# A change to a kernel

A Trainium2 kernel in Tile. Each change is traced through the code before it is run; then its result is given, and at the end why.

## The inputs

From the reference program:

~~~python
kernel_name = 'mk_seq_postln_d1_jaxref_r8_f17f9a'
_drawn_inputs = setup_inputs
def setup_inputs(seed: int=0):
    np.random.seed(seed)
    _w = jnp.asarray
    def _L0_attn_setup():
        import jax, jax.numpy as jnp
        import numpy as np
        H, KV, HD, HID = (32, 8, 128, 512)
        THETA, FACTOR, HI_FF, LO_FF, ORIG_MAX = (500000.0, 8.0, 4.0, 1.0, 1024)
        def _llama3_inv_freq():
            inv = 1.0 / THETA ** (np.arange(0, HD, 2, dtype=np.float64) / HD)
            wavelen = 2.0 * np.pi / inv
            low_wl = ORIG_MAX / LO_FF
            high_wl = ORIG_MAX / HI_FF
            smooth = (ORIG_MAX / wavelen - LO_FF) / (HI_FF - LO_FF)
            scaled = np.where(wavelen > low_wl, inv / FACTOR, inv)
            mid = (wavelen <= low_wl) & (wavelen >= high_wl)
            scaled = np.where(mid, (1 - smooth) * inv / FACTOR + smooth * inv, scaled)
            return scaled.astype(np.float32)
        def _rope_cos_sin(T):
            inv = _llama3_inv_freq()
            pos = np.arange(T, dtype=np.float32)
            freqs = pos[:, None] * inv[None, :]
            emb = np.concatenate([freqs, freqs], axis=-1)
            return (jnp.asarray(np.cos(emb)), jnp.asarray(np.sin(emb)))
        def _rotate_half(x):
            x1, x2 = jnp.split(x, 2, axis=-1)
            return jnp.concatenate([-x2, x1], axis=-1)
        key = jax.random.key(seed)
        ks = jax.random.split(key, 5)
        s = 1.0 / np.sqrt(HID)
        return {'x': jax.random.normal(ks[0], (1, 256, HID), jnp.float32), 'wq': jax.random.normal(ks[1], (HID, H * HD), jnp.float32) * s, 'wk': jax.random.normal(ks[2], (HID, KV * HD), jnp.float32) * s, 'wv': jax.random.normal(ks[3], (HID, KV * HD), jnp.float32) * s, 'wo': jax.random.normal(ks[4], (H * HD, HID), jnp.float32) * s}
    _L0_attn_in = _L0_attn_setup()
    def _L0_ffn_setup():
        import jax, jax.numpy as jnp
        import numpy as np
        RMS_EPS = 1e-05
        key = jax.random.key(seed)
        k1, k2, k3, k4 = jax.random.split(key, 4)
        B, S, H, I = (1, 256, 512, 1792)
        x = jax.random.normal(k1, (B, S, H), dtype=jnp.float32)
        ln_w = jnp.ones((H,), dtype=jnp.float32)
        gate_w = jax.random.normal(k2, (I, H), dtype=jnp.float32) * 0.02
        up_w = jax.random.normal(k3, (I, H), dtype=jnp.float32) * 0.02
        down_w = jax.random.normal(k4, (H, I), dtype=jnp.float32) * 0.02
        return {'x': x, 'ln_w': ln_w, 'gate_w': gate_w, 'up_w': up_w, 'down_w': down_w}
    _L0_ffn_in = _L0_ffn_setup()
    _d = {'L0_attn_x': _L0_attn_in['x'], 'L0_attn_wq': _L0_attn_in['wq'], 'L0_attn_wk': _L0_attn_in['wk'], 'L0_attn_wv': _L0_attn_in['wv'], 'L0_attn_wo': _L0_attn_in['wo'], 'L0_ffn_ln_w': _L0_ffn_in['ln_w'], 'L0_ffn_gate_w': _L0_ffn_in['gate_w'], 'L0_ffn_up_w': _L0_ffn_in['up_w'], 'L0_ffn_down_w': _L0_ffn_in['down_w']}
    _x0 = _d['L0_attn_x']
    _d['L0_attn_x'] = jax.random.normal(jax.random.fold_in(jax.random.key(seed), 1), (1, 1024, 512), dtype=_x0.dtype)
    del _x0
    return _d
def setup_inputs(seed=0):
    import zlib
    import numpy as np
    out = dict(_drawn_inputs(seed))
    spreads = {'L0_ffn_ln_w': (1.0, 0.2)}
    factors = {}
    for name, (base, spread) in spreads.items():
        noise = np.random.default_rng([zlib.crc32(name.encode()), seed]).standard_normal(out[name].shape)
        drawn = base * np.exp(spread * noise) if base else spread * noise
        out[name] = jnp.asarray(drawn.astype(out[name].dtype))
    for name, factor in factors.items():
        out[name] = (out[name] * factor).astype(out[name].dtype)
    return out
~~~

## The kernel

This version passes the check below.

~~~python
import math
from collections import deque
from contextlib import ExitStack
import concourse.bass as bass
import concourse.tile as tile
from concourse import mybir
from concourse._compat import with_exitstack
from concourse.masks import make_identity
F32 = mybir.dt.float32
BF16 = mybir.dt.bfloat16
AF = mybir.ActivationFunctionType
ALU = mybir.AluOpType
AX = mybir.AxisListType
PSUM = bass.MemoryType.PSUM
P = 128
T = 1024
HID = 512
OH = HID // 2
HEADS = 32
KV = 8
HD = 128
REP = HEADS // KV
INNER = 1792
NT = T // P
NC = HID // P
NI = INNER // P
W = 512
Q = 32
B = P // Q
VW = 2 * HD
EPS = 1e-5
MASKED = 3.0e38
ORDER = [7, 1, 5, 3, 4, 2, 6, 0]
REGION = 10
TURNED = 8
ISSUED = 12
LANDED = 3
NORMED = 4
STATISTICS = 1
FACTORS = 3
TURN = 0.5
COPY = 5
PAIR = 7
HEAVY = 33 + 36 + NT // 2 * PAIR
HELD = 1
KEPT = PAIR
FIRST = [6, 11, 16]
MOST = 2.5
STEP = 3.5
LAG = 7
LEAST = 2
@with_exitstack
def kernel_body(
    ctx: ExitStack,
    tc: tile.TileContext,
    x: bass.AP,
    x_t: bass.AP,
    wq: bass.AP,
    wk: bass.AP,
    wv: bass.AP,
    wo: bass.AP,
    ln_w: bass.AP,
    gate_t: bass.AP,
    up_t: bass.AP,
    down_t: bass.AP,
    rope_cos: bass.AP,
    rope_sin: bass.AP,
    out: bass.AP,
):
    nc = tc.nc
    scale = 1.0 / math.sqrt(HD)
    def pool(name, bufs, **kw):
        return ctx.enter_context(tc.tile_pool(name=name, bufs=bufs, **kw))
    const = pool("const", 1)
    small = pool("small", 6)
    wide = pool("wide", 1)
    qp = pool("qp", 2)
    wp = pool("wp", 12)
    cp = pool("cp", 11)
    ps_s = pool("ps_s", 2, space=PSUM)
    ps_m = pool("ps_m", 4, space=PSUM)
    def matmul(*args, **kw):
        tc.keep_in_program_order(nc.tensor.matmul(*args, **kw))
    def turn(dst, src):
        tc.keep_in_program_order(nc.tensor.transpose(dst, src, ident))
    def pair(name):
        return ps_s.tile([P, 2 * W], F32, tag="pair", name=name)
    def mbank(name):
        return ps_m.tile([P, W], F32, tag="mbank", name=name)
    def stat(tag, name):
        return small.tile([P, 1], F32, tag=tag, name=name)
    def rows(name):
        return wp.tile([P, W], F32, tag="w", name=name)
    def piece(name):
        return cp.tile([P, T], F32, tag="c", name=name)
    x_in, sums, res = x, [], [None] * NT
    for k in range(NT // 2):
        t = const.tile([P, 7, OH], F32, tag=f"sums{k}", name=f"sums{k}")
        sums.append(t)
        for n in range(2):
            flat = t[:, 2 * n : 2 * n + 2, :].rearrange("p n f -> p (n f)")
            res[ORDER[2 * k + n]] = flat
    ident = const.tile([P, P], F32, tag="ident", name="ident")
    make_identity(nc, ident)
    eps = const.tile([P, 2], F32, tag="eps", name="eps")
    nc.gpsimd.memset(eps[:, 0:1], EPS)
    nc.gpsimd.memset(eps[:, 1:2], EPS * EPS)
    lnw = const.tile([P, NC], F32, tag="lnw", name="lnw")
    mvs = const.tile([P, NT, 2], F32, tag="mvs", name="mvs")
    rs = const.tile([P, 2, NT], F32, tag="rs", name="rs")
    def statistics(i, mv, name):
        parts = small.tile([P, 6], F32, tag="bn", name=f"{name}_bn{i}")
        nc.vector.bn_stats(parts, res[i])
        nc.vector.bn_aggr(mv, parts)
    with ExitStack() as att:
        ap = att.enter_context(tc.tile_pool(name="ap", bufs=2))
        xy = att.enter_context(tc.tile_pool(name="xy", bufs=1))
        mask = xy.tile([P, T], BF16, tag="mask", name="mask")
        nc.gpsimd.memset(mask, 0.0)
        for h in range(REP):
            nc.gpsimd.affine_select(
                mask[h * Q : (h + 1) * Q, T - Q :],
                mask[h * Q : (h + 1) * Q, T - Q :],
                pattern=[[-1, Q]],
                base=0,
                channel_multiplier=1,
                compare_op=ALU.is_ge,
                fill=MASKED,
            )
        xT = wide.tile([P, NC, T], F32, tag="wide", name="xT")
        cos, sin = piece("cos"), piece("sin")
        wvs, wks, wqs, wos = {}, {}, {}, {}
        def load_wv(m):
            t = piece(f"wv{m}").rearrange("p (c f) -> p c f", c=NC)
            src = wv[:, m * VW : (m + 1) * VW]
            nc.sync.dma_start(t, src.rearrange("(c p) f -> p c f", p=P))
            wvs[m] = t
        def load_wk(g):
            t = ap.tile([P, NC, HD], F32, tag="wk", name=f"wk{g}")
            src = wk[:, g * HD : (g + 1) * HD]
            nc.sync.dma_start(t, src.rearrange("(c p) f -> p c f", p=P))
            nc.gpsimd.tensor_scalar(t, t, -scale, 1.0, ALU.mult, ALU.mult)
            wks[g] = t
        def load_wq(n):
            if n >= HEADS:
                return
            t = rows(f"wq{n}").rearrange("p (c f) -> p c f", c=NC)
            src = wq[:, n * HD : (n + 1) * HD]
            nc.sync.dma_start(t, src.rearrange("(c p) f -> p c f", p=P))
            wqs[n] = t
        def load_wo(g):
            blocks = {}
            for r in range(2):
                for c in range(2):
                    t = rows(f"wo{g}_{r}{c}").rearrange("p (h f) -> p h f", h=2)
                    h0 = (g * REP + 2 * r) * HD
                    src = wo[h0 : h0 + 2 * HD, c * OH : (c + 1) * OH]
                    nc.sync.dma_start(t, src.rearrange("(h p) f -> p h f", p=P))
                    blocks[r, c] = t
            b11, b12, b21, b22 = (blocks[k] for k in ((0, 0), (0, 1), (1, 0), (1, 1)))
            if g == KV - 1:
                wos[g] = b11, b12, b21, b22
                return
            u1, u2, u4 = (
                rows(f"{n}_{g}").rearrange("p (h f) -> p h f", h=2)
                for n in ("u1", "u2", "u4")
            )
            u3 = b12
            nc.gpsimd.tensor_tensor(u1, b12, b11, ALU.subtract)
            nc.gpsimd.tensor_tensor(u3, b22, b12, ALU.subtract)
            nc.gpsimd.tensor_tensor(u2, b22, u1, ALU.subtract)
            nc.gpsimd.tensor_tensor(u4, b21, u2, ALU.subtract)
            wos[g] = (b11, b21, b22), (u1, u2, u3, u4)
        def load_x(k):
            for n in range(2):
                i = ORDER[2 * k + n]
                to = sums[k][:, 2:4, :] if n else sums[k][:, 1:7:5, :]
                src = x_in[i * P : (i + 1) * P, :]
                nc.sync.dma_start(to, src.rearrange("p (n f) -> p n f", n=2))
            a1, _, _, a5, a6, a7, a3 = (sums[k][:, n, :] for n in range(7))
            nc.gpsimd.memset(a1, 0.0)
            nc.gpsimd.memset(sums[k][:, 4:6, :], 0.0)
            nc.gpsimd.tensor_tensor(a3, a3, a5, ALU.subtract)
        load_wk(0)
        for h in range(2):
            ts = slice(h * W, (h + 1) * W)
            for c in range(NC):
                queue_of = nc.scalar if (c + h) % 2 == 0 else nc.sync
                queue_of.dma_start(xT[:, c, ts], x_t[c * P : (c + 1) * P, ts])
            if h == 0:
                nc.scalar.dma_start(cos, rope_cos)
                nc.sync.dma_start(sin, rope_sin)
        for n in range(REP):
            load_wq(n)
        load_wv(0)
        load_wk(1)
        load_wo(0)
        for k in range(NT // 2):
            load_x(k)
        nc.sync.dma_start(lnw, ln_w.rearrange("(c p) -> p c", p=P))
        kTs, qTs, vs = {}, {}, {}
        def values(m, j):
            if j % 4 == 0:
                vs[m, j // 4] = piece(f"v{m}_{j // 4}").rearrange("p (j f) -> p j f", j=4)
            pv = mbank(f"v_ps{m}_{j}")[:, :VW]
            for c in range(NC):
                matmul(
                    pv,
                    lhsT=xT[:, c, j * P : (j + 1) * P],
                    rhs=wvs[m][:, c, :],
                    start=(c == 0),
                    stop=(c == NC - 1),
                )
                if c == NC - 1:
                    nc.scalar.copy(vs[m, j // 4][:, j % 4, :], pv)
                yield VW / W
        def project(dst, w, h, name):
            ts = slice(h * W, (h + 1) * W)
            ps = mbank(f"{name}_ps{h}")
            for c in range(NC):
                matmul(
                    ps,
                    lhsT=w[:, c, :],
                    rhs=xT[:, c, ts],
                    start=(c == 0),
                    stop=(c == NC - 1),
                )
                if c < NC - 1:
                    yield 1
            b = ap.tile([P, W], F32, tag="rope_b", name=f"{name}_b{h}")
            shape = "p (n q) -> p n q"
            def like(t):
                return t.rearrange(shape, q=Q) if len(dst.shape) == 3 else t
            nc.vector.tensor_tensor(dst, like(ps), like(cos[:, ts]), ALU.mult)
            nc.vector.tensor_tensor(b[:64, :], ps[64:, :], sin[64:, ts], ALU.mult)
            nc.vector.tensor_tensor(b[64:, :], ps[:64, :], sin[:64, ts], ALU.mult)
            nc.gpsimd.tensor_tensor(dst, dst, like(b), ALU.add)
            yield 1
        def project_keys(g, h):
            if h == 0:
                kTs[g] = piece(f"kT{g}")
            yield from project(kTs[g][:, h * W : (h + 1) * W], wks[g], h, f"k{g}")
        def project_queries(g, head, h):
            if head == 0 and h == 1:
                qTs[g] = qp.tile([P, T // Q, REP, Q], F32, tag="q", name=f"qT{g}")
            if h == 0:
                load_wq(g * REP + head + 4)
            n = W // Q
            dst = qTs[g][:, h * n : (h + 1) * n, head, :]
            yield from project(dst, wqs[g * REP + head], h, f"q{g}_{head}")
        def projections(g):
            keys = [(NC, project_keys(g, h)) for h in range(2)]
            return keys + [(NC, project_queries(g, a, 1)) for a in range(REP)]
        def some_values(m, js):
            return [(NC * VW / W, values(m, j)) for j in js]
        scaled = None
        def scores(g, t, qT, kT, x):
            nonlocal scaled
            n, i, b = (t + 1) * Q, t // B, t % B
            full = (i + 1) * P
            u = f"{g}_{t}"
            s = pair(f"s{u}")
            for k0 in range(0, n, W):
                k1 = min(n, k0 + W)
                matmul(
                    s[:, k0:k1],
                    lhsT=qT[:, t, :, :].rearrange("p h q -> p (h q)"),
                    rhs=kT[:, k0:k1],
                    start=True,
                    stop=True,
                )
            low = stat("low", f"low{u}")
            nc.vector.tensor_tensor_reduce(
                out=s[:, :n],
                in0=s[:, :n],
                in1=mask[:, T - n :],
                scale=1.0,
                scalar=MASKED,
                op0=ALU.add,
                op1=ALU.min,
                accum_out=low,
            )
            p = piece(f"p{u}")
            if n < full:
                nc.gpsimd.memset(p[:, n:full], 0.0)
            total = stat("total", f"total{u}")
            nc.scalar.activation(
                p[:, :n], s[:, :n], AF.Exp, bias=low, scale=-1.0, accum_out=total
            )
            share = stat("share", f"share{u}")
            nc.vector.reciprocal(share, total)
            scaled = nc.scalar.activation(p[:, :n], p[:, :n], AF.Copy, scale=share)
            nc.vector.transpose(
                x[:, :, :, b, :].rearrange("p b j q -> p j b q"),
                p[:, :full].rearrange("p (j b k) -> p j b k", b=B, k=Q),
            )
        xs, ys = (
            xy.tile([P, REGION * B * P], F32, tag=n, name=n) for n in ("turned", "moved")
        )
        def place(g, p, i):
            if spare(g, p):
                return "queries", 0, NT
            return ("moved", 0, i + 1) if p % 2 == 0 else ("moved", REGION - i - 1, REGION)
        def overlap(a, b):
            return a[0] == b[0] and a[1] < b[2] and b[1] < a[2]
        def part(region, p, i):
            n = (i + 1) * B * P
            return region[:, :n] if p % 2 == 0 else region[:, REGION * B * P - n :]
        def spare(g, p):
            return g == KV - 1 and p in (0, 4)
        def turned(g, p, i):
            if g == KV - 1 and p in (2, 6):
                x = wide.tile([P, NC, T], F32, tag="wide", name=f"x{g}_{i}")
                x = x.rearrange("p c t -> p (c t)")[:, : (i + 1) * B * P]
            else:
                x = part(xs, p, i)
            return x.rearrange("p (b j t q) -> p b j t q", b=B, t=B, q=Q)
        def gather(g, p, i, x):
            if spare(g, p):
                y = qp.tile([P, T // Q, REP, Q], F32, tag="q", name=f"y{g}_{i}")
                y = y.rearrange("p t h q -> p (t h q)")[:, : (i + 1) * B * P]
            else:
                y = part(ys, p, i)
            y = y.rearrange("p (h j q) -> p h j q", h=REP, q=P)
            for h in range(REP):
                for b in range(B):
                    last = g == KV - 1 and i == ORDER[-1]
                    (nc.scalar if last and b % 2 else nc.sync).dma_start(
                        y[b * Q : (b + 1) * Q, h].rearrange("p j q -> p (j q)"),
                        x[h * Q : (h + 1) * Q, b].rearrange(
                            "p j t q -> p (j t q)"
                        ),
                    )
            return y
        done_of = [0] * (NT // 2)
        whole = [False] * NT
        draining = False
        due_at = {}
        unknown = []
        def statistics(i):
            k = ORDER.index(i)
            parts = small.tile([P, 6], F32, tag="bn", name=f"ln1_bn{i}")
            nc.vector.bn_stats(parts, res[i])
            nc.vector.bn_aggr(mvs[:, k, :], parts)
        def complete(i):
            whole[i] = True
            due_at[i] = now + STATISTICS
            if draining:
                statistics(i)
            else:
                unknown.append(i)
        def conclude(k):
            a = sums[k]
            a1, a2, a4, a5, a6, a7, a3 = (a[:, n, :] for n in range(7))
            add = nc.gpsimd.tensor_tensor
            add(a6, a1, a6, ALU.add)
            add(a1, a1, a2, ALU.add)
            add(a3, a3, a5, ALU.add)
            add(a2, a6, a3, ALU.add)
            add(a7, a6, a7, ALU.add)
            add(a4, a7, a4, ALU.add)
            add(a5, a7, a5, ALU.add)
        def project_alone(g, i, oT):
            nonlocal now
            while done_of[ORDER.index(i) // 2] < KV - 1:
                now += early.step()
            y = mbank(f"y{g}_{i}")
            b11, b12, b21, b22 = wos[g]
            for c, (top, low) in enumerate(((b11, b21), (b12, b22))):
                for h in range(REP):
                    matmul(
                        y[:, c * OH : (c + 1) * OH],
                        lhsT=oT[:, h * P : (h + 1) * P],
                        rhs=(top if h < 2 else low)[:, h % 2, :],
                        start=(h == 0),
                        stop=(h == REP - 1),
                    )
                    if c and h == REP - 1:
                        nc.vector.tensor_tensor(res[i], y, res[i], ALU.add)
                        complete(i)
                    if h % 2:
                        yield 1
        def project_pair(g, k, oT):
            (b11, b21, b22), (u1, u2, u3, u4) = wos[g]
            a11, a12, a21, a22 = (oT[:, n * 2 * P :][:, : 2 * P] for n in range(4))
            s = ap.tile([P, 3, 2 * P], F32, tag="os", bufs=1, name=f"os{g}_{k}")
            s1, s2, s4, s3 = s[:, 0], s[:, 1], s[:, 2], a21
            nc.gpsimd.tensor_tensor(s1, a21, a22, ALU.add)
            nc.gpsimd.tensor_tensor(s2, s1, a11, ALU.subtract)
            nc.gpsimd.tensor_tensor(s3, a11, a21, ALU.subtract)
            nc.gpsimd.tensor_tensor(s4, a12, s2, ALU.subtract)
            products = (
                (a11, b11), (a12, b21), (a22, u4), (s1, u1), (s2, u2), (s3, u3), (s4, b22),
            )
            for n, (a, b) in enumerate(products):
                if n % 2 == 0:
                    y = mbank(f"y{g}_{k}_{n}").rearrange("p (n f) -> p n f", n=2)
                for h in range(2):
                    matmul(
                        y[:, n % 2, :],
                        lhsT=a[:, h * P : (h + 1) * P],
                        rhs=b[:, h, :],
                        start=h == 0,
                        stop=h == 1,
                    )
                if n % 2 or n == 6:
                    n0 = n - n % 2
                    to, out = sums[k][:, n0 : n + 1, :], y[:, : n + 1 - n0, :]
                    nc.vector.tensor_tensor(to, out, to, ALU.add)
                if n == 6:
                    done_of[k] += 1
                    if done_of[k] == KV - 1:
                        conclude(k)
                yield 1
        held, both = [], {}
        class Late:
            def __init__(self, g, i, y, at):
                nonlocal queue
                queue = max(at + TURNED, queue) + ISSUED
                self.at = queue + LANDED
                self.weighed = False
                self.place = place(g, ORDER.index(i), i)
                self.left = self.units(g, i)
                self.work = self.pieces(g, i, y)
            @staticmethod
            def units(g, i):
                p = ORDER.index(i)
                if g == KV - 1:
                    return i + 1 + REP
                return i + 1 + (PAIR if p % 2 and not Late.kept(g, p) else 0)
            @staticmethod
            def kept(g, p):
                return g == KV - 2 and p // 2 >= HELD
            def step(self):
                units = next(self.work, 0)
                self.left -= units
                return units
            def pieces(self, g, i, y):
                u = f"{g}_{i}"
                o = mbank(f"o{u}")
                col = (g % 2) * HD
                p = ORDER.index(i)
                keep = self.kept(g, p)
                for j in range(i + 1):
                    matmul(
                        o,
                        lhsT=vs[g // 2, j // 4][:, j % 4, col : col + HD],
                        rhs=y[:, :, j, :],
                        start=(j == 0),
                        stop=(j == i),
                    )
                    if j < i:
                        yield 1
                k = p // 2
                first = (g, k) not in both
                if first and keep:
                    both[g, k] = piece(f"held{k}")
                elif first:
                    both[g, k] = ap.tile([P, 2 * W], F32, tag="oT", name=f"oT{u}")
                oT = both[g, k][:, (p % 2) * W :][:, :W]
                nc.scalar.copy(oT, o)
                self.weighed = True
                self.at = now + COPY
                yield 1
                if g == KV - 1:
                    yield from project_alone(g, i, oT)
                elif not first and keep:
                    held.append((PAIR, project_pair(g, k, both[g, k])))
                elif not first:
                    yield from project_pair(g, k, both[g, k])
                    if k == NT // 2 - 1 and g < KV - 2:
                        load_wo(g + 1)
        class Early:
            def __init__(self, pieces, coming=()):
                self.total = sum(units for units, _ in pieces)
                self.known = self.total
                if coming is held:
                    self.total += (NT // 2 - HELD) * PAIR
                self.coming = coming
                self.work = self.steps(pieces)
                self.done = 0.0
            def steps(self, pieces):
                for _, piece_of in pieces:
                    yield from piece_of
                for _, piece_of in self.coming:
                    yield from piece_of
            def there(self):
                return self.known + sum(units for units, _ in self.coming)
            def step(self):
                assert self.done < self.there()
                units = next(self.work)
                self.done += units
                return units
        now = queue = 0.0
        late, tiles = deque(), []
        def make_room(g, p, i):
            nonlocal now
            for l in tiles:
                while overlap(l.place, place(g, p, i)) and not l.weighed:
                    now += l.step()
        def deal(early, limit, coming, weights, must):
            nonlocal now
            while early.done < must:
                now += early.step()
            rate, passed = math.inf, 0.0
            for k, weight in enumerate(weights):
                passed += weight
                there = limit - early.done
                there += sum(l.left for l in late if l.at <= now + k * STEP)
                there += sum(units for begin, units in coming if begin <= k)
                rate = min(rate, there / passed)
            end = now + rate * weights[0]
            while now + 0.5 < end:
                l = next((l for l in list(late)[:2] if l.at <= now), None)
                if l is not None:
                    units = l.step()
                    if not units:
                        late.remove(l)
                elif early.done < min(limit, early.there()):
                    units = early.step()
                else:
                    break
                now += units
        def run(until, early, pace, must=0, least=0, limit=None):
            nonlocal now
            limit = early.total if limit is None else limit
            filled = 0
            while early.done < min(must, FIRST[-1]):
                now += early.step()
            while now < until or filled < least:
                l = next((l for l in list(late)[:2] if l.at <= now), None)
                if l is not None:
                    units = l.step()
                    if not units:
                        late.remove(l)
                elif early.done < min(pace, limit) or (filled < least and early.done < limit):
                    units = early.step()
                else:
                    break
                now += units
                filled += units
            while early.done < must:
                now += early.step()
        for _, piece_of in projections(0):
            for _ in piece_of:
                pass
        for g in range(KV):
            todo = [(NC, project_queries(g, a, 0)) for a in range(REP)]
            if g == 0:
                todo += some_values(0, range(NT))
            if g + 1 < KV:
                todo += projections(g + 1)
            m = g // 2 + 1
            if m < KV // 2:
                half = some_values(m, range(4) if g % 2 == 0 else range(4, NT))
                todo[-2:-2] = half
            early = Early(todo, held if g == KV - 1 else ())
            slots = T // Q
            slot = (early.total - FIRST[-1] + HEAVY) / slots
            weight = [0.75 + 0.25 * 2 * (t + 1) / (slots + 1) for t in range(slots)]
            weights = [weight[i * B + b] for i in ORDER for b in range(B)]
            passed = 0.0
            due = now
            for p, i in enumerate(ORDER):
                if p == 1 and g % 2 == 0 and g // 2 + 1 < KV // 2:
                    load_wv(g // 2 + 1)
                if g == KV - 1 and p == 1:
                    load_wo(g)
                if p == 4 and g + 2 < KV:
                    load_wk(g + 2)
                x = turned(g, p, i)
                for b in range(B):
                    t = i * B + b
                    if b == B - 1:
                        make_room(g, p, i)
                    scores(g, t, qTs[g], kTs[g], x)
                    now += (t + 1) * Q / W
                    if b == B - 1:
                        tiles.append(Late(g, i, gather(g, p, i, x), now))
                        late.append(tiles[-1])
                    passed += weight[t]
                    done = p * B + b + 1
                    first = FIRST[min(done, len(FIRST)) - 1]
                    due += slot * weight[t]
                    if done <= len(FIRST):
                        due += first - ([0] + FIRST)[done - 1]
                    if g < KV - 2:
                        pace = first + (early.total - FIRST[-1]) * passed / slots
                        must = max(first, early.total - MOST * max(0, slots - done))
                        if g == 0:
                            must = max(must, first + min(2 * NT, 2 * done))
                        run(due, early, pace, must, LEAST)
                    else:
                        limit = early.total - (KEPT if g == KV - 1 else 0)
                        coming = [
                            ((k + 1) * B + LAG - done, Late.units(g, ORDER[k]))
                            for k in range(p + (b == B - 1), len(ORDER))
                        ]
                        deal(early, limit, coming, weights[done - 1 :], first)
                        while done == slots and early.done < min(limit, early.there()):
                            now += early.step()
                    due = min(due, now)
            assert g + 1 == KV or early.done == early.total
        nT = wide.tile([P, NC, T], F32, tag="wide", name="nT")
        def factors(k0, k1):
            var = mvs[:, k0:k1, 1]
            with tc.issue_after(scaled.ins):
                nc.scalar.activation(rs[:, 0, k0:k1], var, AF.Sqrt, bias=eps[:, 0:1])
                nc.scalar.activation(
                    rs[:, 1, k0:k1], var, AF.Sqrt, bias=eps[:, 1:2], scale=1.0 + EPS
                )
            nc.vector.reciprocal(rs[:, :, k0:k1], rs[:, :, k0:k1])
        def norm(k, n):
            tc.keep_in_program_order(
                nc.vector.tensor_scalar(
                    n,
                    res[ORDER[k]],
                    mvs[:, k, 0:1],
                    rs[:, 1, k : k + 1],
                    ALU.subtract,
                    ALU.mult,
                )
            )
        def turn_norm(k, n):
            i = ORDER[k]
            pt = mbank(f"nt_ps{i}").rearrange("p (c t) -> p c t", c=NC)
            for c in range(NC):
                turn(pt[:, c, :], n[:, c * P : (c + 1) * P])
            nc.vector.tensor_tensor(
                nT[:, :, i * P : (i + 1) * P],
                pt,
                lnw.unsqueeze(2).to_broadcast([P, NC, P]),
                ALU.mult,
            )
        known = begun = 0
        norms = deque()
        def begin_norm():
            nonlocal known, begun
            ready = next((k for k in range(NT) if not whole[ORDER[k]]), NT)
            if begun == min(ready, NT - 1) or len(norms) == 2:
                return
            at = max(now, due_at[ORDER[begun]]) + NORMED
            if begun == known:
                factors(known, min(ready, NT - 1))
                known = min(ready, NT - 1)
                at += FACTORS
            n = ap.tile([P, W], F32, tag="rope_b", name=f"n{ORDER[begun]}")
            norm(begun, n)
            at = max([at] + [n[0] for n in norms])
            norms.append((at, begun, n))
            begun += 1
        draining = True
        for i in unknown:
            statistics(i)
            due_at[i] = max(due_at[i], now) + STATISTICS * len(unknown)
        while late or norms or early.done < early.total or begun < NT - 1:
            begin_norm()
            l = next((l for l in list(late)[:2] if l.at <= now), None)
            if early.done < early.total:
                units = early.step()
            elif norms and norms[0][0] <= now:
                _, k, n = norms.popleft()
                turn_norm(k, n)
                units = TURN
            elif l is not None:
                units = l.step()
                if not units:
                    late.remove(l)
            else:
                units = 0
                now = min([l.at for l in list(late)[:2]] + [at for at, _, _ in list(norms)[:1]])
            now += units
    with ExitStack() as ffn:
        gp = ffn.enter_context(tc.tile_pool(name="gp", bufs=2))
        fp = ffn.enter_context(tc.tile_pool(name="fp", bufs=1))
        half = NC // 2
        t0, t1 = slice(0, W), slice(W, T)
        a11, a12 = nT[:, :half, t0], nT[:, half:, t0]
        a21, a22 = nT[:, :half, t1], nT[:, half:, t1]
        ns = qp.tile([P, 4, half, W], F32, tag="q", name="ns")
        s1, s2, s3, s4 = (ns[:, k] for k in range(4))
        nc.vector.tensor_tensor(s1, a21, a22, ALU.add)
        def blocks(m, k, src):
            w = piece(f"w{k}_{m}").rearrange("p (c h f) -> p c h f", c=NC, h=2)
            for h in range(2):
                c0 = (m + h * NI // 2) * P
                nc.sync.dma_start(
                    w[:, :, h, :],
                    src[:, c0 : c0 + P].rearrange("(c p) f -> p c f", p=P),
                )
            b11, b12 = w[:, :half, 0, :], w[:, :half, 1, :]
            b21, b22 = w[:, half:, 0, :], w[:, half:, 1, :]
            t = piece(f"t{k}_{m}").rearrange("p (n c f) -> p n c f", n=4, c=half)
            u1, u2, u3, u4 = (t[:, n] for n in range(4))
            nc.gpsimd.tensor_tensor(u1, b12, b11, ALU.subtract)
            nc.gpsimd.tensor_tensor(u2, b22, u1, ALU.subtract)
            nc.gpsimd.tensor_tensor(u3, b22, b12, ALU.subtract)
            nc.gpsimd.tensor_tensor(u4, u2, b21, ALU.subtract)
            return b11, b21, b22, u1, u2, u3, u4
        def product(out, w, x):
            for c in range(half):
                matmul(
                    out,
                    lhsT=w[:, c, :],
                    rhs=x[:, c, :],
                    start=(c == 0),
                    stop=(c == half - 1),
                )
            return out
        def lower(m, k, w, between=None):
            u = f"{k}_{m}"
            pb = pair(f"pb{u}")
            p4 = product(pb[:, W:], w[6], a22)
            if between:
                between()
            p5 = product(pb[:, :W], w[3], s1)
            return p5, p4
        def strassen(m, k, w, p5, p4, c11, c12, c21, c22):
            b11, b21, b22, u1, u2, u3, u4 = w
            u = f"{k}_{m}"
            def bank(name):
                return mbank(f"{name}{u}")
            def kept(tag):
                return gp.tile([P, W], F32, tag=tag, name=f"{tag}{u}")
            p1, p2 = product(bank("p1"), b11, a11), product(bank("p2"), b21, a12)
            p1s, v2, v3, v4 = kept("p1s"), kept("v2"), kept("v3"), kept("v4")
            nc.scalar.copy(p1s, p1)
            nc.vector.tensor_tensor(c11, p2, p1s, ALU.add)
            p6 = product(bank("p6"), u2, s2)
            nc.vector.tensor_tensor(v2, p6, p1s, ALU.add)
            nc.vector.tensor_tensor(v4, p5, v2, ALU.add)
            p7 = product(bank("p7"), u3, s3)
            nc.vector.tensor_tensor(v3, p7, v2, ALU.add)
            nc.vector.tensor_tensor(c22, p5, v3, ALU.add)
            nc.vector.tensor_tensor(c21, v3, p4, ALU.subtract)
            p3 = product(bank("p3"), b22, s4)
            nc.vector.tensor_tensor(c12, p3, v4, ALU.add)
        hT = {}
        first = qp.tile([P, 4, T], F32, tag="q", name="hT")
        for m in range(NI // 2):
            wg, wu = blocks(m, "g", gate_t), blocks(m, "u", up_t)
            pg = lower(m, "g", wg)
            if m == 0:
                factors(NT - 1, NT)
                n = gp.tile([P, W], F32, tag="v4", name=f"n{ORDER[-1]}")
                norm(NT - 1, n)
            pu = lower(m, "u", wu, (lambda: turn_norm(NT - 1, n)) if m == 0 else None)
            if m == 0:
                nc.vector.tensor_tensor(s2, s1, a11, ALU.subtract)
                nc.vector.tensor_tensor(s3, a11, a21, ALU.subtract)
                nc.vector.tensor_tensor(s4, a12, s2, ALU.subtract)
            for k in (m, m + NI // 2):
                if m < 2:
                    hT[k] = first[:, len(hT), :]
                elif k == NI - 1:
                    hT[k] = piece(f"hT{k}")
                else:
                    hT[k] = fp.tile([P, T], F32, tag=f"h{k}", name=f"hT{k}")
            at = [(m, t0), (m + NI // 2, t0), (m, t1), (m + NI // 2, t1)]
            gs = [
                fp.tile([P, W], F32, tag=f"g{n}", name=f"g{n}_{m}") for n in range(4)
            ]
            strassen(m, "g", wg, *pg, *gs)
            for g in gs:
                nc.scalar.activation(g, g, AF.Silu)
            hs = [hT[k][:, ts] for k, ts in at]
            strassen(m, "u", wu, *pu, *hs)
            for g, h in zip(gs, hs):
                nc.gpsimd.tensor_tensor(h, h, g, ALU.mult)
            if m == 0:
                for k, i in enumerate(ORDER):
                    tc.keep_in_program_order(
                        nc.vector.tensor_scalar(
                            res[i],
                            res[i],
                            mvs[:, k, 0:1],
                            rs[:, 0, k : k + 1],
                            ALU.subtract,
                            ALU.mult,
                        )
                    )
        t = piece("wd")
        wd = [rows(f"wd{k}") for k in range(NI - 2)] + [t[:, :W], t[:, W:]]
        for k in range(NI):
            nc.sync.dma_start(wd[k], down_t[k * P : (k + 1) * P, :])
        for i in range(NT):
            n = 2 if i == NT - 1 else 1
            part = small.tile([P, n, 6], F32, tag=f"bn{n}", name=f"ln2_bn{i}")
            for h in range(n):
                fs = slice(h * HID // n, (h + 1) * HID // n)
                y = mbank(f"f{i}_{h}")[:, : HID // n]
                for m in range(NI):
                    matmul(
                        y,
                        lhsT=hT[m][:, i * P : (i + 1) * P],
                        rhs=wd[m][:, fs],
                        start=(m == 0),
                        stop=(m == NI - 1),
                    )
                nc.vector.tensor_tensor(res[i][:, fs], y, res[i][:, fs], ALU.add)
                nc.vector.bn_stats(part[:, h, :], res[i][:, fs])
            mv = small.tile([P, 2], F32, tag="mv", name=f"ln2_mv{i}")
            nc.vector.bn_aggr(mv, part.rearrange("p n s -> p (n s)"))
            r = stat("rstd", f"ln2_r{i}")
            nc.scalar.activation(r, mv[:, 1:2], AF.Sqrt, bias=eps[:, 0:1])
            nc.vector.reciprocal(r, r)
            o = gp.tile([P, W], F32, tag="v2", name=f"o{i}")
            for h in range(n):
                fs = slice(h * HID // n, (h + 1) * HID // n)
                engine, queue_of = [(nc.vector, nc.sync), (nc.gpsimd, nc.scalar)][h]
                engine.tensor_scalar(
                    o[:, fs], res[i][:, fs], mv[:, 0:1], r, ALU.subtract, ALU.mult
                )
                queue_of.dma_start(out[i * P : (i + 1) * P, fs], o[:, fs])
def _rope_tables():
    import numpy as np
    theta, factor, hi_ff, lo_ff, orig_max = 500000.0, 8.0, 4.0, 1.0, 1024
    inv = 1.0 / theta ** (np.arange(0, HD, 2, dtype=np.float64) / HD)
    wavelen = 2.0 * np.pi / inv
    low_wl = orig_max / lo_ff
    high_wl = orig_max / hi_ff
    smooth = (orig_max / wavelen - lo_ff) / (hi_ff - lo_ff)
    scaled = np.where(wavelen > low_wl, inv / factor, inv)
    mid = (wavelen <= low_wl) & (wavelen >= high_wl)
    scaled = np.where(mid, (1 - smooth) * inv / factor + smooth * inv, scaled)
    freqs = np.arange(T, dtype=np.float32)[:, None] * scaled.astype(np.float32)[None, :]
    cos, sin = np.cos(freqs).T, np.sin(freqs).T
    return (
        np.ascontiguousarray(np.concatenate([cos, cos])),
        np.ascontiguousarray(np.concatenate([sin, -sin])),
    )
def kernel(**inputs):
    import numpy as np
    from concourse import bacc
    from concourse.bass_utils import run_bass_kernel_spmd
    given = {k: np.asarray(a) for k, a in inputs.items()}
    cos, sin = _rope_tables()
    arrays = {
        "x": given["L0_attn_x"].reshape(T, HID),
        "x_t": given["L0_attn_x"].reshape(T, HID).T,
        "wq": given["L0_attn_wq"],
        "wk": given["L0_attn_wk"],
        "wv": given["L0_attn_wv"],
        "wo": given["L0_attn_wo"],
        "ln_w": given["L0_ffn_ln_w"],
        "gate_t": given["L0_ffn_gate_w"].T,
        "up_t": given["L0_ffn_up_w"].T,
        "down_t": given["L0_ffn_down_w"].T,
        "rope_cos": cos,
        "rope_sin": sin,
    }
    arrays = {k: np.ascontiguousarray(a) for k, a in arrays.items()}
    nc = bacc.Bacc("TRN2", target_bir_lowering=False, num_devices=1)
    args = [
        nc.dram_tensor(k, a.shape, mybir.dt.from_np(a.dtype), kind="ExternalInput").ap()
        for k, a in arrays.items()
    ]
    out = nc.dram_tensor("out", (T, HID), F32, kind="ExternalOutput").ap()
    with tile.TileContext(nc) as tc:
        kernel_body(tc, *args, out)
    r = run_bass_kernel_spmd(nc, [arrays], core_ids=[0])
    return r.results[0]["out"].reshape(1, T, HID)
~~~

## The check

Each version is built for the chip and then run in the instruction-level simulator with its race detector on. The run must end, and the outputs must be finite and agree with the reference within bounds. A version can fail by a data race, a semaphore race, a deadlock, NaN or inf, wrong values, a read of memory that it has not written, or a refusal by the build. The simulator fills memory that was never written with NaN and refuses most reads of bytes that still belong to an earlier tile. Tile gives a tile its slot at its first write; tiles of one tag take their slots in the order in which the code first writes them, while other ready work may be reordered; a deadlock over slots is found when the kernel is built.

## Change 1, to the kernel above

~~~diff
--- before.py
+++ after.py
@@ -44,7 +44,7 @@
 HEAVY = 33 + 36 + NT // 2 * PAIR
 HELD = 1
 KEPT = PAIR
-FIRST = [6, 11, 16]
+OWN = [0] * (KV - 1) + [2]
 MOST = 2.5
 STEP = 3.5
 LAG = 7
@@ -250,7 +250,8 @@
             yield from project(dst, wqs[g * REP + head], h, f"q{g}_{head}")
         def projections(g):
             keys = [(NC, project_keys(g, h)) for h in range(2)]
-            return keys + [(NC, project_queries(g, a, 1)) for a in range(REP)]
+            heads = [(1, a) for a in range(REP)] + [(0, a) for a in range(REP - OWN[g])]
+            return keys + [(NC, project_queries(g, a, h)) for h, a in heads]
         def some_values(m, js):
             return [(NC * VW / W, values(m, j)) for j in js]
         scaled = None
@@ -525,8 +526,6 @@
             nonlocal now
             limit = early.total if limit is None else limit
             filled = 0
-            while early.done < min(must, FIRST[-1]):
-                now += early.step()
             while now < until or filled < least:
                 l = next((l for l in list(late)[:2] if l.at <= now), None)
                 if l is not None:
@@ -545,7 +544,8 @@
             for _ in piece_of:
                 pass
         for g in range(KV):
-            todo = [(NC, project_queries(g, a, 0)) for a in range(REP)]
+            todo = [(NC, project_queries(g, a, 0)) for a in range(REP - OWN[g], REP)]
+            own = NC * OWN[g]
             if g == 0:
                 todo += some_values(0, range(NT))
             if g + 1 < KV:
@@ -553,11 +553,12 @@
             m = g // 2 + 1
             if m < KV // 2:
                 half = some_values(m, range(4) if g % 2 == 0 else range(4, NT))
-                todo[-2:-2] = half
+                todo[-3:-3] = half
             early = Early(todo, held if g == KV - 1 else ())
             slots = T // Q
-            slot = (early.total - FIRST[-1] + HEAVY) / slots
-            weight = [0.75 + 0.25 * 2 * (t + 1) / (slots + 1) for t in range(slots)]
+            slot = (early.total - own + HEAVY) / slots
+            share = 0.25 if g < KV - 2 else 0.5
+            weight = [1 - share + share * 2 * (t + 1) / (slots + 1) for t in range(slots)]
             weights = [weight[i * B + b] for i in ORDER for b in range(B)]
             passed = 0.0
             due = now
@@ -578,17 +579,12 @@
                     if b == B - 1:
                         tiles.append(Late(g, i, gather(g, p, i, x), now))
                         late.append(tiles[-1])
+                    due += slot * weight[t]
                     passed += weight[t]
                     done = p * B + b + 1
-                    first = FIRST[min(done, len(FIRST)) - 1]
-                    due += slot * weight[t]
-                    if done <= len(FIRST):
-                        due += first - ([0] + FIRST)[done - 1]
                     if g < KV - 2:
-                        pace = first + (early.total - FIRST[-1]) * passed / slots
-                        must = max(first, early.total - MOST * max(0, slots - done))
-                        if g == 0:
-                            must = max(must, first + min(2 * NT, 2 * done))
+                        pace = early.total * passed / slots
+                        must = early.total - MOST * max(0, slots - done)
                         run(due, early, pace, must, LEAST)
                     else:
                         limit = early.total - (KEPT if g == KV - 1 else 0)
@@ -596,7 +592,7 @@
                             ((k + 1) * B + LAG - done, Late.units(g, ORDER[k]))
                             for k in range(p + (b == B - 1), len(ORDER))
                         ]
-                        deal(early, limit, coming, weights[done - 1 :], first)
+                        deal(early, limit, coming, weights[done - 1 :], own * min(1, done / 3))
                         while done == slots and early.done < min(limit, early.there()):
                             now += early.step()
                     due = min(due, now)
~~~

### Trace

**Step 1. The diff, hunk by hunk.**
- Constants: `FIRST` goes and `OWN = [0]*7 + [2]` arrives.
- `projections(g)`: now also emits the h=0 query halves of heads `range(REP - OWN[g])`. Touches tags "q", "w", "rope_b", "mbank".
- `run`: the forced prefix loop goes.
- Group head: `todo` holds only the `OWN[g]` own heads; `own = NC * OWN[g]`.
- `half` is inserted at -3 instead of -2; `slot`, `share` and `weight` change.
- Slot loop: new `pace` and `must`; the group 0 floor `first + min(2 * NT, 2 * done)` goes.
- `deal` gets `own * min(1, done / 3)` as its `must`.

**Step 2. Names.** Does any `FIRST` or loop-level `first` survive? All uses in `run`, `slot`, `due`, `pace`, `must` and `deal` are rewritten. The `first` in `pieces` and the `first = qp.tile(...)` later are their own bindings. The new `share` is shadowed by the local `share = stat(...)` in `scores`. `for h, a in heads` matches the tuples `(1, a)` and `(0, a)`.

**Step 3. Are queries written before `scores` reads them?** `qTs[g]` is created at `head == 0 and h == 1`, which is first among the query pieces. Group 0 runs `projections(0)` to the end up front. For g = 1..6 all eight halves lie in group g-1. At done=32 `must = early.total - MOST * 0`, so groups 0..5 drain fully. Group 6 drains by `while done == slots and early.done < min(limit, early.there())`.
Group 7 lacks heads 2 and 3 of h=0, that is t < 16. `ORDER` starts with i=7, so t=28..31 read only h=1. The next tile, i=1, reads t=4..7 at done=5. `must` is 2.67, 5.33, 8 at done 1, 2, 3, and the own pieces are the first 8 units. They are emitted before slot 4.

**Step 4. Weights for those projections.** `load_wq(g*REP+head+4)` now runs one group earlier, at each h=0. `projections(0)` loads wq4..7; group 0 loads wq8..11 while projecting group 1; group 5 loads wq28..31. Each wq is loaded before the group that projects it. In group 7 the index reaches 32 and returns. `wks[g+1]` was loaded at p==4 of group g-1, and wk1 in the prologue.

**Step 5. Could tag "w" (12 slots) deadlock?** In the prologue wq0..3 and wo0 (four blocks, u1, u2, u4) make 11, and wq4 makes 12. When wq5 is allocated, wq0's last matmul has already been written in the code, since h=1 precedes h=0. In group g at head a: 7 for wo, 4-a of the current wq, a next ones and one new, again 12. `load_wo(g+1)` follows the last `project_pair` of g, so the old seven have no later reader; at most five wq are live, total 12. `load_wo(7)` at p==1 sees wo6 (7) plus 4, with wq30 and wq31 finished at slot 3: 11. It fits.

**Step 6. Group 0 values without their floor.** Does the first Late read `vs` too soon? `todo` is 16 units of values, 28 units up to the insertion point, 8 of `half`, then 12: total 64. `slot` = (64+97)/32 = 5.03. At t=28..31 the weights are about 1.19 to 1.23, so `pace` grows about 2.4 a slot. After three runs early.done is about 7.5 and now about 13.1; the fourth scores bring now to about 15.1. Late's `at` is 15.1+8+12+3 = 38.1. For slots 5..8 `LEAST` gives 2 units each, so early.done is about 18 at now about 27. The 16 value units precede the first `o` matmul. The forced path, `make_room` at p=2, comes at slot 12, still after those value units.

**Step 7. `half` against `load_wv`.** `values(m, j)` reads `wvs[m]`, set at p==1 of an even group, after four slots. In group 0 `half` starts at unit 44 against about 10 done. In groups 2 and 4 it starts at unit 28, with `pace` about 7 after four slots and `LEAST` 8. Odd groups use a wv already loaded. `must` is negative until late. The later half of each m is drained in the odd group before group 2m needs it.

**Step 8. Tag "c" (11 slots).** kT[g+1] now starts at the head of group g for g ≥ 1; kT[g-1] has no later reader then. Worst count in group 2: cos, sin, kT2, kT3, v0 twice, v1 twice, wv2, v2_0: 10, leaving one for p. Group 6: cos, sin, two kT, two v3, three held: 9. Both fit even if v0 is still live.

**Step 9. Tags "q" and "wide".** qT[g+1] takes the slot of qT[g-1], whose scores are already emitted. In group 7 `y` at p=0 takes qT6's slot, and at p=4 `make_room` has weighed p=0's tile. The "wide" tile for p=2 needs xT finished: the own heads, the last readers of xT, end at slot 3, p=2 starts after slot 8.

**Step 10. Tags "rope_b", "os", "oT", "mbank".** Early pieces run serially, so one `rope_b` is open at a time. Held pairs run only in group 7's early work, where Late calls `project_alone`, so two `os` tiles do not interleave. A third live `oT` would need p=1's pair unfinished when p=4 is weighed. Late comes first in `run` and `deal`; entries are spaced by `ISSUED` = 12 and a tile's four slots last about 15 to 20 units, so the backlog stays short. This depends on timing rather than on a single line. In mbank at most early and two Lates hold a bank.

**Step 11. Early accounting in groups 6 and 7.** Group 7: known 8, total 29, limit 22. `deal` stops at `early.there()`. `project_alone` steps until `done_of` reaches 7, and a pair is in `held` before its group 7 tile, because Late moves in a window of two. With k=0 not held, group 7's first tiles need nothing from early. The drain loop reaches 29 when all three pairs are present. The assert for g < 7 holds by step 3. The steeper `share` 0.5 keeps a mean weight of 1.

**Step 12. Engines and arithmetic.** No new instruction kind appears. Matmuls stay in program order through `keep_in_program_order`, PSUM tiles are the same, and Tile places the waits. Only emission order moves, and each value's inputs stay the same.

**Step 13. Weighing.** The riskiest access is the group 7 read of h=0 queries at t=4, closed by `own * min(1, done / 3)`; second is Late's read of `vs` in group 0, closed by `LEAST` and the 23-unit delay. What remains is a slot deadlock in "w" or "oT", counted as exactly full or timing-bound. The forecast is a pass.

Verdict before the run: it passes the check (chance of passing: 86 in 100).

### Result

The version passed the check.

## Why change 1 passed

A near version read memory that it had not written, or went out of bounds:

~~~text
RuntimeError: Attempt to read data for sbuf tensor qT7_5546 (id: 1065) accessed memory that's potentially conflicting with
  - qT5_3753 (line 245, id: 715)
~~~

From that version to this one:

~~~diff
--- before.py
+++ after.py
@@ -45,5 +45,5 @@
 HELD = 1
 KEPT = PAIR
-OWN = [0] * (KV - 2) + [2, 4]
+OWN = [0] * (KV - 1) + [2]
 MOST = 2.5
 STEP = 3.5
@@ -558,5 +558,6 @@
             slots = T // Q
             slot = (early.total - own + HEAVY) / slots
-            weight = [0.75 + 0.25 * 2 * (t + 1) / (slots + 1) for t in range(slots)]
+            share = 0.25 if g < KV - 2 else 0.5
+            weight = [1 - share + share * 2 * (t + 1) / (slots + 1) for t in range(slots)]
             weights = [weight[i * B + b] for i in ORDER for b in range(B)]
             passed = 0.0
@@ -592,5 +593,5 @@
                             for k in range(p + (b == B - 1), len(ORDER))
                         ]
-                        deal(early, limit, coming, weights[done - 1 :], min(own, 2 * NC * done / 3))
+                        deal(early, limit, coming, weights[done - 1 :], own * min(1, done / 3))
                         while done == slots and early.done < min(limit, early.there()):
                             now += early.step()
~~~

Group 7 is the weak spot: `OWN = [0] * (KV - 1) + [2]` leaves the h=0 halves of heads 2 and 3 (8 units) to be projected inside that group. `ORDER` begins 7, 1. The first four slots read t=28..31, which are h=1 columns; the fifth reads t=4, an h=0 column, for all four heads. `own * min(1, done / 3)` makes `deal` emit 8 units by the third slot, so both halves stand in the code before that read. The queries of every earlier group are projected whole before that group starts, and groups 0 to 6 drain their early work at their last slot.

The near version left all four h=0 halves, 16 units, to group 7 and forced only `min(own, 2 * NC * done / 3)`. After four slots that is 10.67, so 11 units were certain. Head 3 is units 13 to 16 and head 2 is complete only at unit 12. Unless `deal` emitted all 16 by its own pacing, the scores of t=4 came before at least one write. The message fits: the read of `qT7` met bytes still belonging to `qT5`, which had the same slot, as `qp` has two. The failing slot is inferred, likely t=4; the message does not name it.

The rule comes from the message and the stated check: the simulator refuses most reads of bytes not yet written by the new tile, this read of `qT7` among them.

On a chip. No chip run of this version is shown, and a pass in the simulator leaves that open.

The trace in hindsight. Steps 3 and 13 decided it: 2.67, 5.33, 8 at slots 1 to 3 against a first h=0 read at the fifth slot. The message fits a break of the near run at that same read.

Step 7: "`must` is negative until late" is false. In group 0, 64 - 2.5 × (32 - done) is positive from slot 7; in groups 2 and 4, with total 48, from slot 13.

Step 10: "Late comes first in `run` and `deal`" is false for `deal`, which opens with `while early.done < must`. That step also rested on estimated timing for the third `oT`, and its 15 to 20 units for a tile's four slots is too long for the second tile of group 0: by step 6, `now` goes only from 15.1 at the fourth slot's scores to about 27 after slot 8. The pass settles this doubt, the exactly full "w" of step 5 and the early accounting of step 11 for the build and simulator.

To carry over. When projection work moves between groups, find the first slot in `ORDER` that reads each moved half and check that the forced unit count after the preceding slot covers every head's last unit.
